# A change to a kernel

A Trainium2 kernel in Tile for eight cores. Each change is traced through the code before it is run; then its result is given, and at the end why.

## The inputs

From the reference program:

~~~python
kernel_name = 'mk_macaron_d1_jaxref_r8_b7d470'
_drawn_inputs = setup_float32
def setup_float32(seed: int=0):
    np.random.seed(seed)
    _w = jnp.asarray
    def _L0_attn_setup():
        import jax, jax.numpy as jnp
        import numpy as np
        B, T, C = (4, 512, 128)
        H = 16
        D = C // H
        W_SCALE = 0.02
        key = jax.random.key(0)
        ks = jax.random.split(key, 9)
        inp = {'x': jax.random.normal(ks[0], (B, T, C), dtype=jnp.float32)}
        for i, nm in enumerate(['q', 'k', 'v', 'o']):
            inp[f'W{nm}'] = jax.random.normal(ks[1 + i], (C, C), dtype=jnp.float32) * W_SCALE
            inp[f'b{nm}'] = jnp.zeros((C,), dtype=jnp.float32)
        return inp
    _L0_attn_in = _L0_attn_setup()
    def _L0_ffn_setup():
        import jax, jax.numpy as jnp
        import numpy as np
        E = 8
        K = 2
        CAP_FACTOR = 1.0
        key = jax.random.key(0)
        k0, k1, k2, k3 = jax.random.split(key, 4)
        B, S, M, H = (4, 256, 128, 512)
        x = jax.random.normal(k0, (B, S, M), jnp.float32)
        wg = jax.random.normal(k1, (M, E), jnp.float32) * 0.02
        w1 = jax.random.normal(k2, (E, M, H), jnp.float32) * 0.02
        b1 = jnp.zeros((E, H), jnp.float32)
        w2 = jax.random.normal(k3, (E, H, M), jnp.float32) * 0.02
        b2 = jnp.zeros((E, M), jnp.float32)
        return {'x': x, 'wg': wg, 'w1': w1, 'b1': b1, 'w2': w2, 'b2': b2}
    _L0_ffn_in = _L0_ffn_setup()
    _d = {'L0_attn_x': _L0_attn_in['x'], 'L0_attn_Wq': _L0_attn_in['Wq'], 'L0_attn_bq': _L0_attn_in['bq'], 'L0_attn_Wk': _L0_attn_in['Wk'], 'L0_attn_bk': _L0_attn_in['bk'], 'L0_attn_Wv': _L0_attn_in['Wv'], 'L0_attn_bv': _L0_attn_in['bv'], 'L0_attn_Wo': _L0_attn_in['Wo'], 'L0_attn_bo': _L0_attn_in['bo'], 'L0_ffn_wg': _L0_ffn_in['wg'], 'L0_ffn_w1': _L0_ffn_in['w1'], 'L0_ffn_b1': _L0_ffn_in['b1'], 'L0_ffn_w2': _L0_ffn_in['w2'], 'L0_ffn_b2': _L0_ffn_in['b2']}
    _x0 = _d['L0_attn_x']
    _d['L0_attn_x'] = jax.random.normal(jax.random.fold_in(jax.random.key(0), 1), (8, 512, 128), dtype=_x0.dtype)
    del _x0
    return _d
def setup_float32(seed=0):
    import zlib
    import numpy as np
    out = dict(_drawn_inputs(seed))
    spreads = {'L0_attn_bq': (0.0, 2.0),
     'L0_attn_bk': (0.0, 2.0),
     'L0_attn_bv': (0.0, 0.369),
     'L0_attn_bo': (0.0, 0.1),
     'L0_ffn_b1': (0.0, 0.381),
     'L0_ffn_b2': (0.0, 0.1)}
    factors = {'L0_attn_Wq': 37.826, 'L0_attn_Wk': 23.844, 'L0_attn_Wv': 8.0}
    for name, (base, spread) in spreads.items():
        noise = np.random.default_rng([zlib.crc32(name.encode()), seed]).standard_normal(out[name].shape)
        drawn = base * np.exp(spread * noise) if base else spread * noise
        out[name] = jnp.asarray(drawn.astype(out[name].dtype))
    for name, factor in factors.items():
        out[name] = (out[name] * factor).astype(out[name].dtype)
    return out
def setup_inputs():
    return {k: jnp.asarray(v).astype(jnp.bfloat16) for k, v in setup_float32(0).items()}
~~~

## The kernel

This version passes the check below.

~~~python
import ml_dtypes
import numpy as np
import concourse.bass as bass
from concourse import mybir
from concourse.kernels.custom_comms.mesh import tile_mesh_allgather_device
BF = mybir.dt.bfloat16
F32 = mybir.dt.float32
ALU = mybir.AluOpType
ACTF = mybir.ActivationFunctionType
AX = mybir.AxisListType
GROUPS = [list(range(8))]
CAP = 1024.0
def input_shard_spec():
    return {"L0_attn_x": (("core_a", "core_b", "hbm"), None, None)}
def bc(ap, axis, n):
    a = ap.unsqueeze(axis)
    shape = list(a.shape)
    shape[axis] = n
    return a.to_broadcast(shape)
def kernel(tc, ins, outs):
    nc = tc.nc
    x, out = ins["L0_attn_x"], outs[0]
    p = np.arange(128)
    ident = np.eye(128)
    lstr = (p[:, None] < p[None, :]).astype(np.float64)
    blk16 = ((p[:, None] // 8) == np.arange(16)[None, :]).astype(np.float64)
    bmask = ((p[:, None] // 8) == (p[None, :] // 8)).astype(np.float64)
    fold = np.eye(128)
    fold[127, :] = -1.0
    fold[:, 127] = 0.0
    ctab = nc.inline_tensor(
        np.concatenate([ident, fold, lstr, bmask, blk16], 1).astype(ml_dtypes.bfloat16), name="ctab"
    )
    lt = np.zeros((8, 8, 128), np.float32)
    for me in range(8):
        lt[me, :me, :] = 1.0
    ltab = nc.inline_tensor(lt.astype(ml_dtypes.bfloat16), name="ltab")
    with (
        tc.sbuf_pool(name="const", bufs=1) as cp,
        tc.sbuf_pool(name="work", bufs=1) as wp,
        tc.sbuf_pool(name="hp", bufs=6) as hp,
        tc.sbuf_pool(name="prp", bufs=4) as prp,
        tc.psum_pool(name="pu", bufs=4) as pu,
        tc.psum_pool(name="py", bufs=2) as py,
        tc.psum_pool(name="pm", bufs=2) as pm,
    ):
        x_bf = cp.tile([128, 4, 128], BF, name="x_bf")
        xr = x[:, :, :].rearrange("b (p j) c -> p (b j) c", p=128)
        ct = cp.tile([128, 528], BF, name="ct")
        wg = cp.tile([128, 8], BF, name="wg")
        w1r = cp.tile([128, 8, 512], BF, name="w1r")
        w1b = cp.tile([128, 6, 512], BF, name="w1b")
        w1 = cp.tile([128, 8, 512], BF, name="w1")
        w2 = cp.tile([128, 8, 4, 128], BF, name="w2")
        wraw = cp.tile([128, 4, 128], BF, name="wraw")
        w1v = ins["L0_ffn_w1"][:, :, :].rearrange("e c h -> c e h")
        w2v = ins["L0_ffn_w2"][:, :, :].rearrange("e (p k) c -> p e k c", k=4)
        nc.sync.dma_start(out=x_bf[:, 0:2, :], in_=xr[:, 0:2, :])
        nc.scalar.dma_start(out=x_bf[:, 2:4, :], in_=xr[:, 2:4, :])
        nc.sync.dma_start(out=ct[:], in_=ctab[:, :])
        nc.scalar.dma_start(out=wg[:], in_=ins["L0_ffn_wg"][:, :])
        nc.gpsimd.dma_start(out=w1[127:128, :, :], in_=ins["L0_ffn_b1"][:, :].unsqueeze(0))
        nc.scalar.preload_act_table_set("natural_log_exp_and_others")
        def load_w1b(a, b):
            src = ins["L0_ffn_w1"][a:b, 127, :].unsqueeze(0).to_broadcast([127, b - a, 512])
            nc.sync.dma_start(out=w1b[0:127, a - 2 : b - 2, :], in_=src)
        def load_w1(a, b):
            nc.sync.dma_start(out=w1r[:, a:b, :], in_=w1v[:, a:b, :])
        load_w1(0, 1)
        load_w1(1, 2)
        idn, fld, lst, bm, b16 = ct[:, 0:128], ct[:, 128:256], ct[:, 256:384], ct[:, 384:512], ct[:, 512:528]
        pid = nc.gpsimd.partition_id()
        lme = cp.tile([8, 128], BF, name="lme")
        nc.gpsimd.dma_start(out=lme[:], in_=ltab[bass.ds(pid, 1), :, :].rearrange("o r p -> (o r) p"))
        b2s = cp.tile([8, 128], BF, name="b2s")
        nc.gpsimd.dma_start(out=b2s[:], in_=ins["L0_ffn_b2"][:, :])
        load_w1(2, 3)
        load_w1b(2, 3)
        nc.sync.dma_start(out=w2[:, 0:2, :, :], in_=w2v[:, 0:2, :, :])
        load_w1(3, 4)
        load_w1b(3, 4)
        load_w1(4, 5)
        load_w1b(4, 5)
        bkv = cp.tile([2, 256], BF, name="bkv")
        nc.gpsimd.memset(bkv[:, 0:128], 1.0)
        nc.gpsimd.memset(bkv[:, 128:256], 0.0)
        bq2 = cp.tile([2, 128], BF, name="bq2")
        nc.gpsimd.memset(bq2[:], 1.0)
        bo = cp.tile([1, 128], BF, name="bo")
        def late_loads():
            nc.vector.memset(w2[0:1, 2, 0, 0:2], 0.0)
            nc.sync.dma_start(out=w2[:, 2:4, :, :], in_=w2v[:, 2:4, :, :])
            load_w1(5, 6)
            load_w1b(5, 6)
            load_w1(6, 8)
            load_w1b(6, 8)
            nc.sync.dma_start(out=w2[:, 4:6, :, :], in_=w2v[:, 4:6, :, :])
            nc.sync.dma_start(out=w2[:, 6:8, :, :], in_=w2v[:, 6:8, :, :])
            for i, n in enumerate("qkvo"):
                nc.sync.dma_start(out=wraw[:, i, :], in_=ins["L0_attn_W" + n][:, :])
            nc.sync.dma_start(out=bkv[0:1, 0:128], in_=ins["L0_attn_bk"][:].unsqueeze(0))
            nc.sync.dma_start(out=bkv[0:1, 128:256], in_=ins["L0_attn_bv"][:].unsqueeze(0))
            nc.sync.dma_start(out=bq2[0:1, :], in_=ins["L0_attn_bq"][:].unsqueeze(0))
            nc.sync.dma_start(out=bo[:], in_=ins["L0_attn_bo"][:].unsqueeze(0))
        junk = cp.tile([128, 512], BF, name="junk")
        nc.vector.memset(junk[:], 1.0)
        one2 = cp.tile([2, 512], BF, name="one2")
        nc.vector.memset(one2[:], 1.0)
        onec = cp.tile([128, 1], BF, name="onec")
        nc.vector.memset(onec[:], 1.0)
        one8 = cp.tile([8, 128], BF, name="one8")
        nc.vector.memset(one8[:], 1.0)
        epsr = cp.tile([1, 8], BF, name="epsr")
        for e in range(8):
            nc.vector.memset(epsr[:, e : e + 1], -1e-7 * e)
        e127 = cp.tile([1, 128], BF, name="e127")
        nc.vector.memset(e127[:], 0.0)
        nc.vector.memset(e127[:, 127:128], 1.0)
        epst = cp.tile([128, 1], F32, name="epst")
        nc.vector.memset(epst[:], 1e-5)
        neg1 = cp.tile([128, 1], F32, name="neg1")
        nc.vector.memset(neg1[:], -1.0)
        H0, H1 = slice(0, 2), slice(2, 4)
        G3, Q2, Q3 = slice(0, 3), slice(2, 3), slice(3, 4)
        UNITS = [(js, e) for js in (H0, Q2, Q3) for e in range(8)]
        xnf = []
        for i in range(2):
            t = wp.tile([128, 4, 128], BF, name="xnf%d" % i)
            nc.vector.memset(t[:, :, 127:128], 1.0)
            xnf.append(t)
        class Norm:
            def __init__(self, xin, xn, tg, ncol):
                self.xin, self.xn, self.tg, self.ncol = xin, xn, tg, ncol
                self.st = wp.tile([128, 4, 6], F32, name="st" + tg)
                self.mv = wp.tile([128, 4, 2], F32, name="mv" + tg)
                self.lg = wp.tile([128, 4], F32, name="lg" + tg)
                self.rs = wp.tile([128, 4], F32, name="rs" + tg)
                self.xt = wp.tile([128, 4, 128], BF, name="xt" + tg)
            def moments(self, js, src=None):
                for j in range(js.start, js.stop):
                    nc.vector.bn_stats(self.st[:, j, :], self.xin[:, j, :] if src is None else src[:, j - js.start, :])
            def scales(self, js):
                for j in range(js.start, js.stop):
                    nc.vector.bn_aggr(self.mv[:, j, :], self.st[:, j, :])
                nc.scalar.activation(self.lg[:, js], self.mv[:, js, 1], ACTF.Ln, bias=epst[:])
                nc.scalar.activation(self.rs[:, js], self.lg[:, js], ACTF.Exp, scale=-0.5)
            def stats(self, js, src=None):
                self.moments(js, src)
                self.scales(js)
            def normalise(self, js, src=None):
                for j in range(js.start, js.stop):
                    x_j = self.xin[:, j, 0 : self.ncol] if src is None else src[:, j - js.start, 0 : self.ncol]
                    nc.vector.tensor_scalar(
                        self.xn[:, j, 0 : self.ncol], x_j,
                        self.mv[:, j, 0:1], self.rs[:, j : j + 1], ALU.subtract, ALU.mult,
                    )
            def transpose(self, js, on_act=False):
                n = js.stop - js.start
                tp = pm.tile([128, n, 128], BF, name="tp", tag="m")
                for j in range(js.start, js.stop):
                    nc.tensor.transpose(tp[:, j - js.start, :], self.xn[:, j, :], idn)
                if on_act:
                    nc.scalar.activation(self.xt[:, js, :], tp[:], ACTF.Copy)
                else:
                    nc.vector.tensor_copy(self.xt[:, js, :], tp[:])
            def apply(self, js, on_act=False):
                self.normalise(js)
                self.transpose(js, on_act)
        class Ffn:
            def __init__(self, xin, nrm, tg, res, pooled):
                self.xin, self.xt, self.tg, self.res = xin, nrm.xt, tg, res
                self.w1k = w1[:].rearrange("c e (p k) -> c e k p", k=4)
                self.hs = {}
                self.pooled = pooled
                self.ys = {}
                self.mx = wp.tile([128, 4, 8], F32, name="mx" + tg)
                self.acc = wp.tile([128, 4, 128], F32, name="acc" + tg)
                self.lps = None
            def logits(self, js, top=True):
                if self.lps is None:
                    self.lps = pm.tile([128, 4, 8], F32, name="lps" + self.tg, tag="m")
                for j in range(js.start, js.stop):
                    nc.tensor.matmul(self.lps[:, j, :], lhsT=self.xt[:, j, :], rhs=wgf[:, 0:8], start=True, stop=False)
                    nc.tensor.matmul(self.lps[:, j, :], lhsT=self.xt[:, j, :], rhs=wgf[:, 8:16], start=False, stop=True)
                if top:
                    self.top2(js)
            def top2(self, js):
                for j in range(js.start, js.stop):
                    nc.vector.max(self.mx[:, j, :], self.lps[:, j, :])
            def counts(self, gate=lambda: None):
                tg, mx = self.tg, self.mx
                M = wp.tile([128, 4, 2, 8], BF, name="M" + tg)
                self.M = M
                nc.vector.tensor_tensor(M[:], bc(self.lps[:], 2, 2), bc(mx[:, :, 0:2], 3, 8), ALU.is_equal)
                Mf = M[:].rearrange("p j k e -> p j (k e)")
                self.Mf = Mf
                cps = pm.tile([1, 2, 16], F32, name="cps", tag="m")
                for i in range(2):
                    nc.tensor.matmul(cps[:], lhsT=onec[:], rhs=Mf[:, 2 * i : 2 * i + 2, :], start=(i == 0), stop=(i == 1))
                cnt = wp.tile([1, 32], BF, name="cnt" + tg)
                nc.vector.tensor_copy(cnt[:], cps[:].rearrange("p i f -> p (i f)"))
                gate()
                every = wp.tile([8, 32], BF, name="every" + tg)
                self.every, self.cnt = every, cnt
                with tc.collective(replica_groups=GROUPS, shared_outs=[every[:]], sems=1) as cc:
                    (recv,) = cc.sems
                    inc = cc.remote_dma_broadcast_einops(
                        every[:], cnt[:], remote_sem=recv, repeat="R p f -> S (R p) f"
                    )
                    cc.wait_inc(recv, inc, acquire=[every[:]])
            def ratio(self):
                tg, mx = self.tg, self.mx
                self.d = wp.tile([128, 4], F32, name="d" + tg)
                self.ex = wp.tile([128, 4], F32, name="ex" + tg)
                nc.vector.tensor_tensor(self.d[:], mx[:, :, 1], mx[:, :, 0], ALU.subtract)
                nc.scalar.activation(self.ex[:], self.d[:], ACTF.Exp)
            def weights(self):
                tg, d, ex = self.tg, self.d, self.ex
                g = wp.tile([128, 4, 2], F32, name="g" + tg)
                nc.vector.tensor_scalar(d[:], ex[:], 1.0, 2.0, ALU.add, ALU.mult)
                nc.vector.reciprocal(g[:, :, 0], d[:])
                nc.vector.tensor_tensor(g[:, :, 1], g[:, :, 0], ex[:], ALU.mult)
                self.MG = wp.tile([128, 4, 2, 8], F32, name="MG" + tg)
                nc.vector.tensor_tensor(self.MG[:], self.M[:], bc(g[:], 3, 8), ALU.mult)
            def positions(self):
                Mf = self.Mf
                self.pos = pm.tile([128, 4, 16], F32, name="pos", tag="m")
                for j in range(4):
                    nc.tensor.matmul(self.pos[:], lhsT=lst, rhs=bc(Mf[:, j, :], 1, 4), start=(j == 0), stop=False)
                for j in range(3):
                    nc.tensor.matmul(self.pos[:, j + 1 : 4, :], lhsT=idn, rhs=bc(Mf[:, j, :], 1, 3 - j), start=False, stop=False)
            def gates(self):
                tg, every, pos = self.tg, self.every, self.pos
                for i in range(2):
                    nc.tensor.matmul(pos[:], lhsT=lme[:], rhs=bc(every[:, 16 * i : 16 * i + 16], 1, 4), start=False, stop=False)
                    nc.tensor.matmul(
                        pos[:, :, 8:16], lhsT=one8[:], rhs=bc(every[:, 16 * i : 16 * i + 8], 1, 4), start=False, stop=(i == 1)
                    )
                V = wp.tile([128, 4, 16], F32, name="V" + tg)
                nc.vector.scalar_tensor_tensor(
                    V[:], pos[:], CAP, self.MG[:].rearrange("p j k e -> p j (k e)"), ALU.is_lt, ALU.mult
                )
                self.G = wp.tile([128, 4, 8], F32, name="G" + tg)
                nc.vector.tensor_tensor(self.G[:], V[:, :, 0:8], V[:, :, 8:16], ALU.add)
                self.Gb = wp.tile([128, 4, 8], BF, name="Gb" + tg)
                nc.vector.tensor_tensor(self.Gb[:], V[:, :, 0:8], V[:, :, 8:16], ALU.add)
            def bias2a(self):
                gtp = pm.tile([8, 4, 128], F32, name="gtp", tag="m")
                for j in range(4):
                    nc.tensor.matmul(gtp[:, j, :], lhsT=self.Gb[:, j, :], rhs=idn, start=True, stop=True)
                self.gt = wp.tile([8, 4, 128], BF, name="gt" + self.tg)
                nc.scalar.activation(self.gt[:], gtp[:], ACTF.Copy)
            def bias2b(self):
                bps = pm.tile([128, 4, 128], F32, name="bps", tag="m")
                for j in range(4):
                    nc.tensor.matmul(bps[:, j, :], lhsT=self.gt[:, j, :], rhs=b2s[:], start=True, stop=True)
                nc.vector.tensor_tensor(self.acc[:, H0, :], bps[:, H0, :], self.acc[:, H0, :], ALU.add)
                nc.vector.tensor_tensor(self.acc[:, H1, :], bps[:, H1, :], self.xin[:, H1, :], ALU.add)
            def up(self, u):
                js, e = UNITS[u]
                n = js.stop - js.start
                h = hp.tile([128, 4, 128 * n], BF, name="h", tag="h")
                self.hs[u] = h
                rhs = self.xt[:, js, :].rearrange("c j t -> c (j t)")
                kk = 4 // n
                for a in range(n):
                    ps = pu.tile([128, kk, 128 * n], F32, name="ups", tag="u")
                    for k in range(kk):
                        nc.tensor.matmul(ps[:, k, :], lhsT=self.w1k[:, e, kk * a + k, :], rhs=rhs, start=True, stop=True)
                    nc.scalar.activation(h[:, kk * a : kk * a + kk, :], ps[:], ACTF.Relu)
            def down(self, u):
                js, e = UNITS[u]
                n = js.stop - js.start
                y = py.tile([128, n, 128], F32, name="y", tag="y")
                self.ys[u] = y
                for j in range(n):
                    for k in range(4):
                        nc.tensor.matmul(
                            y[:, j, :], lhsT=self.hs[u][:, k, 128 * j : 128 * j + 128], rhs=w2[:, e, k, :],
                            start=(k == 0), stop=(k == 3),
                        )
            def combine(self, u):
                js, e = UNITS[u]
                n = js.stop - js.start
                y = self.ys[u]
                if u not in self.pooled:
                    for i in range(n):
                        j = js.start + i
                        nc.vector.scalar_tensor_tensor(
                            (self.res if e == 7 else self.acc)[:, j, :], y[:, i, :], self.G[:, j, e : e + 1],
                            (self.xin if u == 0 else self.acc)[:, j, :], ALU.mult, ALU.add,
                        )
                else:
                    pr = prp.tile([128, n, 128], F32, name="pr", tag="pr")
                    nc.vector.tensor_tensor(pr[:], y[:], bc(self.G[:, js, e], 2, 128), ALU.mult)
                    nc.gpsimd.tensor_tensor(self.acc[:, js, :], self.acc[:, js, :], pr[:], ALU.add)
            def run(self, n0, nd, hook):
                done = 0
                def lower(upto):
                    nonlocal done
                    while done < 24 and done <= upto:
                        if done >= nd:
                            self.down(done)
                        self.combine(done)
                        if done == 2:
                            self.bias2b()
                        hook("down", done)
                        if done == 0:
                            self.bias2a()
                        done += 1
                self.gates()
                for u in range(n0, 24):
                    self.up(u)
                    hook("up", u)
                    lower(min(u - 2 if u < 9 or u > 21 else u - 3, done + 1))
                hook("last", 23)
                lower(23)
        ENG = {mybir.EngineType.SP, mybir.EngineType.PE, mybir.EngineType.Activation, mybir.EngineType.DVE}
        with tc.manual_schedule(engines=ENG):
            def keep_warm(n):
                warm = py.tile([128, 512], F32, name="warm", tag="y")
                for i in range(n):
                    nc.tensor.matmul(warm[:], lhsT=junk[:, 0:128], rhs=junk[:], start=True, stop=True)
            def tick_over(n):
                warm = py.tile([128, 512], F32, name="warm", tag="y")
                for i in range(n):
                    nc.tensor.matmul(warm[:, 0:128], lhsT=junk[:, 0:128], rhs=junk[:, 0:128], start=True, stop=True)
            keep_warm(6)
            n1 = Norm(x_bf, xnf[0], "1", 127)
            n1.stats(H0)
            n1.stats(H1)
            wgp = pu.tile([128, 8], F32, name="wgp", tag="u")
            nc.tensor.matmul(wgp[:], lhsT=e127[:], rhs=epsr[:], start=True, stop=False)
            nc.tensor.matmul(wgp[:], lhsT=fld, rhs=wg[:], start=False, stop=True)
            wgf = cp.tile([128, 16], BF, name="wgf")
            x1 = wp.tile([128, 4, 128], F32, name="x1")
            f1 = Ffn(x_bf, n1, "1", x1, (1, 2, 3, 4, 5))
            def fold_w1(e, on_act):
                wps = pu.tile([128, 512], F32, name="wps", tag="u")
                nc.tensor.matmul(wps[:], lhsT=fld, rhs=w1r[:, e, :], start=True, stop=True)
                if on_act:
                    nc.scalar.activation(w1[0:127, e, :], wps[0:127, :], ACTF.Copy)
                else:
                    nc.vector.tensor_copy(w1[0:127, e, :], wps[0:127, :])
            def sub_w1(e, eng):
                eng.tensor_tensor(w1[0:127, e, :], w1r[0:127, e, :], w1b[0:127, e - 2, :], ALU.subtract)
            n1.normalise(H0)
            nc.vector.tensor_copy(wgf[:, 0:8], wgp[:])
            n1.normalise(H1)
            nc.vector.tensor_tensor(wgf[:, 8:16], wgp[:], wgf[:, 0:8], ALU.subtract)
            fold_w1(0, True)
            n1.transpose(H0)
            n1.transpose(H1)
            fold_w1(1, True)
            f1.logits(H0, False)
            f1.up(0)
            f1.logits(H1, False)
            f1.top2(slice(0, 4))
            sub_w1(2, nc.gpsimd)
            f1.up(1)
            f1.counts(late_loads)
            f1.ratio()
            f1.weights()
            f1.positions()
            f1.down(0)
            f1.up(2)
            f1.down(1)
            sub_w1(3, nc.vector)
            xn2 = wp.tile([128, 4, 128], BF, name="xn2")
            n2 = Norm(x1, xn2, "2", 128)
            xt2 = n2.xt
            fq = wp.tile([128, 512], BF, name="fq")
            eq = wp.tile([128, 512], F32, name="eq")
            rq = wp.tile([128, 512], F32, name="rq")
            fk = wp.tile([128, 4, 128], BF, name="fk")
            ek = wp.tile([128, 4, 128], F32, name="ek")
            rk = wp.tile([128, 4, 128], F32, name="rk")
            vv = wp.tile([128, 4, 144], BF, name="vv")
            nc.gpsimd.memset(vv[:, :, 128:144], 1.0)
            wt = cp.tile([128, 4, 128], BF, name="wt")
            def prep_attn():
                wps = pm.tile([128, 4, 128], BF, name="wtp", tag="m")
                for i in range(4):
                    nc.tensor.transpose(wps[:, i, :], wraw[:, i, :], idn)
                nc.scalar.activation(wt[:], wps[:], ACTF.Copy)
            kq = {}
            def project(js, pools):
                n = js.stop - js.start
                kp, vp, qp = (p.tile([128, n, 128], F32, name="kvq", tag=t) for p, t in pools)
                for i in range(n):
                    nc.tensor.matmul(kp[:, i, :], lhsT=one2[:, 0:128], rhs=bkv[:, 0:128], start=(i == 0), stop=False)
                    nc.tensor.matmul(vp[:, i, :], lhsT=one2[:, 0:128], rhs=bkv[:, 128:256], start=(i == 0), stop=False)
                nc.tensor.matmul(qp[:], lhsT=bq2[:], rhs=one2[:, 0 : 128 * n], start=True, stop=False)
                kq[js.start] = kp, vp, qp[:].rearrange("c j t -> c (j t)")
            def project2(js):
                kp, vp, qp = kq[js.start]
                for w, y in ((1, kp), (2, vp)):
                    for j in range(js.start, js.stop):
                        nc.tensor.matmul(
                            y[:, j - js.start, :], lhsT=xt2[:, j, :], rhs=wt[:, w, :], start=False, stop=(j == js.stop - 1)
                        )
                nc.tensor.matmul(qp, lhsT=wt[:, 0, :], rhs=xt2[:, js, :].rearrange("c j t -> c (j t)"), start=False, stop=True)
            def phi_k1(js):
                kp, vp, qp = kq[js.start]
                nc.vector.tensor_scalar(rk[:, js, :], kp[:], 1.0, None, ALU.min)
            def phi_ke(js):
                nc.scalar.activation(ek[:, js, :], rk[:, js, :], ACTF.Exp, bias=neg1[:])
            def phi_k2(js):
                nc.vector.tensor_tensor(fk[:, js, :], ek[:, js, :], kq[js.start][0][:], ALU.max)
            def copy_v(js):
                nc.scalar.activation(vv[:, js, 0:128], kq[js.start][1][:], ACTF.Copy)
            def phi_q1(js):
                ts = slice(128 * js.start, 128 * js.stop)
                nc.vector.tensor_scalar(rq[:, ts], kq[js.start][2], 1.0, None, ALU.min)
            def phi_qe(js):
                ts = slice(128 * js.start, 128 * js.stop)
                nc.scalar.activation(eq[:, ts], rq[:, ts], ACTF.Exp, bias=neg1[:])
            def phi_q2(js):
                ts = slice(128 * js.start, 128 * js.stop)
                nc.vector.tensor_tensor(fq[:, ts], eq[:, ts], kq[js.start][2], ALU.max)
            spun = {}
            def spin(n):
                if "t" not in spun:
                    spun["t"] = pm.tile([128, 512], F32, name="spun", tag="m")
                for i in range(n):
                    nc.tensor.matmul(spun["t"][:, 0:128], lhsT=junk[:, 0:128], rhs=junk[:, 0:128], start=True, stop=True)
            x1h = wp.tile([128, 4, 128], BF, name="x1h")
            x1l = wp.tile([128, 4, 128], BF, name="x1l")
            def split(js):
                nc.gpsimd.tensor_copy(x1h[:, js, :], x1[:, js, :])
                nc.gpsimd.tensor_tensor(x1l[:, js, :], x1[:, js, :], x1h[:, js, :], ALU.subtract)
            def hook1(what, u):
                if what == "up":
                    if 3 <= u <= 6:
                        sub_w1(u + 1, nc.vector)
                    if u == 8:
                        prep_attn()
                    if u == 11:
                        n2.scales(H0)
                    if u == 13:
                        n2.normalise(H0)
                    if u == 15:
                        n2.transpose(H0)
                    if u == 19:
                        n2.scales(Q2)
                    if u == 21:
                        n2.normalise(Q2)
                    if u == 23:
                        n2.transpose(Q2)
                elif what == "down":
                    if u == 7:
                        n2.moments(H0)
                        split(H0)
                    if u == 15:
                        n2.moments(Q2)
                        split(Q2)
                else:
                    project(G3, ((pu, "u"), (pu, "u"), (pu, "u")))
            aps = {}
            def out_bias(js):
                aps[js.start] = py.tile([128, 2, 128], F32, name="aps", tag="y")
                y = aps[js.start][:]
                nc.tensor.matmul(y, lhsT=idn, rhs=x1h[:, js, :], start=True, stop=False)
                nc.tensor.matmul(y, lhsT=idn, rhs=x1l[:, js, :], start=False, stop=False)
                for i in range(2):
                    nc.tensor.matmul(y[:, i, :], lhsT=one2[0:1, 0:128], rhs=bo[:], start=False, stop=False)
            f1.run(3, 2, hook1)
            n2.moments(Q3)
            project2(G3)
            n2.scales(Q3)
            phi_k1(G3)
            phi_ke(G3)
            spin(10)
            out_bias(H0)
            n2.normalise(Q3)
            n2.transpose(Q3, True)
            split(Q3)
            phi_q1(G3)
            phi_qe(G3)
            phi_k2(G3)
            copy_v(G3)
            project(Q3, ((pm, "m"), (pu, "u"), (pu, "u")))
            spin(2)
            project2(Q3)
            phi_k1(Q3)
            phi_ke(Q3)
            copy_v(Q3)
            phi_q2(G3)
            phi_k2(Q3)
            phi_q1(Q3)
            phi_qe(Q3)
            out_bias(H1)
            spin(6)
            kv = pm.tile([128, 144], F32, name="kv", tag="m")
            for j in range(4):
                nc.tensor.matmul(kv[:], lhsT=fk[:, j, :], rhs=vv[:, j, :], start=(j == 0), stop=(j == 3))
            kvm = wp.tile([128, 144], BF, name="kvm")
            nc.vector.tensor_tensor(kvm[:], kv[:], ct[:, 384:528], ALU.mult)
            phi_q2(Q3)
            spin(4)
            o = wp.tile([128, 4, 128], BF, name="o")
            den = wp.tile([128, 4, 16], F32, name="den")
            rden = wp.tile([128, 4, 16], F32, name="rden")
            ot = wp.tile([128, 4, 128], BF, name="ot")
            x2 = wp.tile([128, 4, 128], F32, name="x2")
            n3 = Norm(x2, xnf[1], "3", 127)
            x3 = wp.tile([128, 4, 128], BF, name="x3")
            f2 = Ffn(x2, n3, "3", x3, ())
            nps = {}
            def numden(js):
                nps[js.start] = pu.tile([128, 2, 144], F32, name="nps", tag="u")
                for i in range(2):
                    j = js.start + i
                    nc.tensor.matmul(
                        nps[js.start][:, i, :], lhsT=fq[:, 128 * j : 128 * j + 128], rhs=kvm[:],
                        start=True, stop=True,
                    )
            def divide(js):
                np_ = nps[js.start]
                nc.vector.tensor_scalar(den[:, js, :], np_[:, :, 128:144], 1e-6, None, ALU.max)
                nc.vector.reciprocal(rden[:, js, :], den[:, js, :])
                nc.vector.tensor_tensor(
                    o[:, js, :].rearrange("p j (h e) -> p j h e", h=16),
                    np_[:, :, 0:128].rearrange("p j (h e) -> p j h e", h=16),
                    bc(rden[:, js, :], 3, 8),
                    ALU.mult,
                )
            def turn(js):
                otp = pm.tile([128, 2, 128], BF, name="otp", tag="m")
                for i in range(2):
                    nc.tensor.transpose(otp[:, i, :], o[:, js.start + i, :], idn)
                nc.scalar.activation(ot[:, js, :], otp[:], ACTF.Copy)
            def out_proj(js):
                for i in range(2):
                    nc.tensor.matmul(
                        aps[js.start][:, i, :], lhsT=ot[:, js.start + i, :], rhs=wt[:, 3, :], start=False, stop=(i == 1)
                    )
            def keep_x2(js):
                nc.scalar.activation(x2[:, js, :], aps[js.start][:], ACTF.Copy)
            numden(H0)
            numden(H1)
            divide(H0)
            spin(8)
            turn(H0)
            divide(H1)
            spin(5)
            out_proj(H0)
            turn(H1)
            n3.stats(H0, aps[0])
            spin(4)
            out_proj(H1)
            n3.moments(H1, aps[2])
            n3.normalise(H0, aps[0])
            spin(10)
            n3.transpose(H0, True)
            n3.scales(H1)
            spin(4)
            f2.logits(H0)
            f2.up(0)
            keep_x2(H0)
            n3.normalise(H1, aps[2])
            f2.up(1)
            n3.transpose(H1)
            f2.logits(H1)
            keep_x2(H1)
            f2.up(2)
            f2.counts()
            f2.ratio()
            f2.weights()
            f2.positions()
            f2.down(0)
            spun.clear()
            ov = out[:, :, :].rearrange("r (p j) c -> p r j c", p=128)
            def send(js):
                n = js.stop - js.start
                got = cp.tile([128, 8, 128 * n], BF, name="got%d" % js.start)
                tile_mesh_allgather_device(
                    tc, got[:], x3[:, js, :].rearrange("p j c -> p (j c)"), "R p f -> S p R f", replica_groups=GROUPS
                )
                nc.sync.dma_start(out=ov[:, :, js, :], in_=got[:].rearrange("p r (j c) -> p r j c", j=n))
            def hook2(what, u):
                if what == "down" and u == 7:
                    send(H0)
                if what == "down" and u == 15:
                    send(Q2)
            f2.run(3, 1, hook2)
            send(Q3)
~~~

## The check

Each version is built for the chip and then run in the instruction-level simulator with its race detector on. The run must end, and the outputs must be finite and agree with the reference within bounds. A version can fail by a data race, a semaphore race, a deadlock, NaN or inf, wrong values, a read of memory that it has not written, or a refusal by the build. The simulator fills memory that was never written with NaN and refuses most reads of bytes that still belong to an earlier tile. Tile gives a tile its slot at its first write; tiles of one tag take their slots in the order in which the code first writes them, while other ready work may be reordered; a deadlock over slots is found when the kernel is built.

## Change 1, to the kernel above

~~~diff
--- before.py
+++ after.py
@@ -49,7 +49,7 @@
         ct = cp.tile([128, 528], BF, name="ct")
         wg = cp.tile([128, 8], BF, name="wg")
         w1r = cp.tile([128, 8, 512], BF, name="w1r")
-        w1b = cp.tile([128, 6, 512], BF, name="w1b")
+        w1b = cp.tile([128, 8, 512], BF, name="w1b")
         w1 = cp.tile([128, 8, 512], BF, name="w1")
         w2 = cp.tile([128, 8, 4, 128], BF, name="w2")
         wraw = cp.tile([128, 4, 128], BF, name="wraw")
@@ -61,9 +61,9 @@
         nc.scalar.dma_start(out=wg[:], in_=ins["L0_ffn_wg"][:, :])
         nc.gpsimd.dma_start(out=w1[127:128, :, :], in_=ins["L0_ffn_b1"][:, :].unsqueeze(0))
         nc.scalar.preload_act_table_set("natural_log_exp_and_others")
-        def load_w1b(a, b):
-            src = ins["L0_ffn_w1"][a:b, 127, :].unsqueeze(0).to_broadcast([127, b - a, 512])
-            nc.sync.dma_start(out=w1b[0:127, a - 2 : b - 2, :], in_=src)
+        def load_w1b(e):
+            src = ins["L0_ffn_w1"][e, 127, :].unsqueeze(0).to_broadcast([127, 512])
+            nc.sync.dma_start(out=w1b[0:127, e, :], in_=src)
         def load_w1(a, b):
             nc.sync.dma_start(out=w1r[:, a:b, :], in_=w1v[:, a:b, :])
         load_w1(0, 1)
@@ -75,12 +75,12 @@
         b2s = cp.tile([8, 128], BF, name="b2s")
         nc.gpsimd.dma_start(out=b2s[:], in_=ins["L0_ffn_b2"][:, :])
         load_w1(2, 3)
-        load_w1b(2, 3)
+        load_w1b(2)
+        load_w1(3, 4)
         nc.sync.dma_start(out=w2[:, 0:2, :, :], in_=w2v[:, 0:2, :, :])
-        load_w1(3, 4)
-        load_w1b(3, 4)
         load_w1(4, 5)
-        load_w1b(4, 5)
+        load_w1b(4)
+        nc.sync.dma_start(out=w2[:, 2:3, :, :], in_=w2v[:, 2:3, :, :])
         bkv = cp.tile([2, 256], BF, name="bkv")
         nc.gpsimd.memset(bkv[:, 0:128], 1.0)
         nc.gpsimd.memset(bkv[:, 128:256], 0.0)
@@ -88,13 +88,16 @@
         nc.gpsimd.memset(bq2[:], 1.0)
         bo = cp.tile([1, 128], BF, name="bo")
         def late_loads():
-            nc.vector.memset(w2[0:1, 2, 0, 0:2], 0.0)
-            nc.sync.dma_start(out=w2[:, 2:4, :, :], in_=w2v[:, 2:4, :, :])
+            nc.vector.memset(w1r[0:1, 5, 0:2], 0.0)
             load_w1(5, 6)
-            load_w1b(5, 6)
-            load_w1(6, 8)
-            load_w1b(6, 8)
-            nc.sync.dma_start(out=w2[:, 4:6, :, :], in_=w2v[:, 4:6, :, :])
+            load_w1b(5)
+            nc.sync.dma_start(out=w2[:, 3:4, :, :], in_=w2v[:, 3:4, :, :])
+            load_w1(6, 7)
+            load_w1b(6)
+            nc.sync.dma_start(out=w2[:, 4:5, :, :], in_=w2v[:, 4:5, :, :])
+            load_w1(7, 8)
+            load_w1b(7)
+            nc.sync.dma_start(out=w2[:, 5:6, :, :], in_=w2v[:, 5:6, :, :])
             nc.sync.dma_start(out=w2[:, 6:8, :, :], in_=w2v[:, 6:8, :, :])
             for i, n in enumerate("qkvo"):
                 nc.sync.dma_start(out=wraw[:, i, :], in_=ins["L0_attn_W" + n][:, :])
@@ -191,15 +194,17 @@
                 tg, mx = self.tg, self.mx
                 M = wp.tile([128, 4, 2, 8], BF, name="M" + tg)
                 self.M = M
+                self.d = wp.tile([128, 4], F32, name="d" + tg)
                 nc.vector.tensor_tensor(M[:], bc(self.lps[:], 2, 2), bc(mx[:, :, 0:2], 3, 8), ALU.is_equal)
                 Mf = M[:].rearrange("p j k e -> p j (k e)")
                 self.Mf = Mf
+                gate()
+                nc.vector.tensor_tensor(self.d[:], mx[:, :, 1], mx[:, :, 0], ALU.subtract)
                 cps = pm.tile([1, 2, 16], F32, name="cps", tag="m")
                 for i in range(2):
                     nc.tensor.matmul(cps[:], lhsT=onec[:], rhs=Mf[:, 2 * i : 2 * i + 2, :], start=(i == 0), stop=(i == 1))
                 cnt = wp.tile([1, 32], BF, name="cnt" + tg)
                 nc.vector.tensor_copy(cnt[:], cps[:].rearrange("p i f -> p (i f)"))
-                gate()
                 every = wp.tile([8, 32], BF, name="every" + tg)
                 self.every, self.cnt = every, cnt
                 with tc.collective(replica_groups=GROUPS, shared_outs=[every[:]], sems=1) as cc:
@@ -210,9 +215,7 @@
                     cc.wait_inc(recv, inc, acquire=[every[:]])
             def ratio(self):
                 tg, mx = self.tg, self.mx
-                self.d = wp.tile([128, 4], F32, name="d" + tg)
                 self.ex = wp.tile([128, 4], F32, name="ex" + tg)
-                nc.vector.tensor_tensor(self.d[:], mx[:, :, 1], mx[:, :, 0], ALU.subtract)
                 nc.scalar.activation(self.ex[:], self.d[:], ACTF.Exp)
             def weights(self):
                 tg, d, ex = self.tg, self.d, self.ex
@@ -335,15 +338,15 @@
             wgf = cp.tile([128, 16], BF, name="wgf")
             x1 = wp.tile([128, 4, 128], F32, name="x1")
             f1 = Ffn(x_bf, n1, "1", x1, (1, 2, 3, 4, 5))
-            def fold_w1(e, on_act):
-                wps = pu.tile([128, 512], F32, name="wps", tag="u")
+            def fold_w1(e, on_act, pool=pu, tag="u"):
+                wps = pool.tile([128, 512], F32, name="wps", tag=tag)
                 nc.tensor.matmul(wps[:], lhsT=fld, rhs=w1r[:, e, :], start=True, stop=True)
                 if on_act:
                     nc.scalar.activation(w1[0:127, e, :], wps[0:127, :], ACTF.Copy)
                 else:
                     nc.vector.tensor_copy(w1[0:127, e, :], wps[0:127, :])
             def sub_w1(e, eng):
-                eng.tensor_tensor(w1[0:127, e, :], w1r[0:127, e, :], w1b[0:127, e - 2, :], ALU.subtract)
+                eng.tensor_tensor(w1[0:127, e, :], w1r[0:127, e, :], w1b[0:127, e, :], ALU.subtract)
             n1.normalise(H0)
             nc.vector.tensor_copy(wgf[:, 0:8], wgp[:])
             n1.normalise(H1)
@@ -351,21 +354,22 @@
             fold_w1(0, True)
             n1.transpose(H0)
             n1.transpose(H1)
-            fold_w1(1, True)
+            fold_w1(1, False)
+            sub_w1(2, nc.gpsimd)
             f1.logits(H0, False)
             f1.up(0)
             f1.logits(H1, False)
             f1.top2(slice(0, 4))
-            sub_w1(2, nc.gpsimd)
             f1.up(1)
             f1.counts(late_loads)
+            fold_w1(3, False, py, "y")
+            sub_w1(4, nc.gpsimd)
             f1.ratio()
             f1.weights()
             f1.positions()
+            f1.up(2)
             f1.down(0)
-            f1.up(2)
             f1.down(1)
-            sub_w1(3, nc.vector)
             xn2 = wp.tile([128, 4, 128], BF, name="xn2")
             n2 = Norm(x1, xn2, "2", 128)
             xt2 = n2.xt
@@ -431,7 +435,7 @@
                 nc.gpsimd.tensor_tensor(x1l[:, js, :], x1[:, js, :], x1h[:, js, :], ALU.subtract)
             def hook1(what, u):
                 if what == "up":
-                    if 3 <= u <= 6:
+                    if 4 <= u <= 6:
                         sub_w1(u + 1, nc.vector)
                     if u == 8:
                         prep_attn()
@@ -562,10 +566,10 @@
             f2.up(1)
             n3.transpose(H1)
             f2.logits(H1)
+            f2.counts()
+            f2.ratio()
             keep_x2(H1)
             f2.up(2)
-            f2.counts()
-            f2.ratio()
             f2.weights()
             f2.positions()
             f2.down(0)
~~~

### Trace

**Step 1. Hunks in order.**
- `w1b` grows from 6 to 8 expert planes, in pool `const`.
- `load_w1b(e)` loads one plane at index `e` instead of `a - 2`.
- Early loads: w1b plane 3 is dropped, `w2[:, 2:3]` is added, order is altered.
- `late_loads`: the gate memset moves from `w2[0:1, 2, 0, 0:2]` to `w1r[0:1, 5, 0:2]`; w1, w1b and w2 arrive in single planes.
- `counts`: `self.d` is created there; `gate()` and the subtract move ahead of `cps`. `ratio` loses both lines.
- `fold_w1` takes a pool and tag; `sub_w1` indexes `w1b[.., e, ..]`.
- Prologue: expert 1's fold copy goes to DVE; `sub_w1(2)` moves earlier; expert 3 is folded through `py`/"y"; expert 4 is subtracted on GpSimd; `up(2)` precedes `down(0)`.
- `hook1`: the range becomes `4 <= u <= 6`.
- Second FFN: `counts` and `ratio` move before `keep_x2(H1)` and `up(2)`.

**Step 2. Space and shape of w1b.**
Growth is 2 × 512 × 2 = 2048 bytes per partition. The largest tiles (`w1r`, `w1b`, `w1`, `w2`) are 8 KiB each and `hp` is 12 KiB, far from 208 KiB.
`ins["L0_ffn_w1"][e, 127, :]` is [512]; unsqueezed it is [1, 512], broadcast to [127, 512]. The destination `w1b[0:127, e, :]` is [127, 512]. Only the source repeats, which the Trainium skill's DMA page allows; the destination names each element once.

**Step 3. Does every expert have rows 0 to 126 of `w1` before `up` reads them?**
- e=0, 1: `fold_w1`. e=2: `sub_w1(2, nc.gpsimd)`, planes from `load_w1(2, 3)` and `load_w1b(2)`.
- e=3: `fold_w1(3, False, py, "y")`, needing only `w1r[:, 3, :]`, from `load_w1(3, 4)`.
- e=4: `sub_w1(4, nc.gpsimd)`, planes from `load_w1(4, 5)` and `load_w1b(4)`.
- e=5, 6, 7: `hook1("up", u)` at u=4, 5, 6 calls `sub_w1(u + 1, nc.vector)`, one trip before `up(u + 1)`.

Planes 0, 1 and 3 of `w1b` stay unwritten. The only reader is `w1b[0:127, e, :]` with e in {2, 4, 5, 6, 7}, so no NaN is read. Row 127 comes from the b1 DMA; both forms write `0:127` only.

**Step 4. Is the fold of expert 3 the same value as the subtraction?**
`fold[127, :] = -1` with identity elsewhere gives output row m = w1[m] − w1[127] in fp32 PSUM, rounded to bf16 by the copy. The subtraction gives the same difference rounded to bf16. Operands of the matmul are bf16 and the output is one 2 KiB bank. The values agree.

**Step 5. Is w2 complete?**
Early: 0:2 and 2:3. Late: 3:4, 4:5, 5:6, 6:8. All eight planes are covered once. `w1r`: 0 to 4 early; 5:6, 6:7, 7:8 late. Complete.

**Step 6. Can the moved gate lock SP?**
SP is kept in written order. `load_w1(5, 6)` overwrites the memset's bytes and waits for DVE. The memset follows `M` on DVE, which needs `lps`, hence logits, `wgf` and x. None of those needs a late load. The loads needed after it by fold 3 and sub 4 were issued before `late_loads` on SP. Even if dependencies covered the whole of `w1r`, the memset would wait only on early loads, on folds 0 and 1 and on sub 2, whose sources are early loads. The gate sits on an acyclic path, and real data replaces the two zeros before `sub_w1(5, nc.vector)`.

**Step 7. Tag "u" in the prologue (4 slots).**
`wgp` slot 0, `wps` for e=0 slot 1, `wps` for e=1 slot 2, `up(0)` slots 3 and 0, `up(1)` slots 1 and 2, `up(2)` slots 3 and 0.
Slot 0 reuse needs both `wgf` reads; these are on DVE before the transposes' copies. `up(1)` needs the expert 1 copy, now on DVE: it follows the two `xt` copies and precedes `top2`. Could that copy wait on something behind it on PE? Its matmul is ahead of `logits(H0)` in PE order, so no. `up(2)` needs Relus of `up(0)`, already in ACT's order.

**Step 8. Tag "y" (2 slots).**
First writes: `warm`, `wps` for e=3, `y` of `down(0)`, `y` of `down(1)`.
`warm` has only PE writes and is freed before `down(0)`. `down(1)` takes the `wps` slot, freed by DVE's `tensor_copy(w1[0:127, 3, :], ..)`. DVE holds that copy after the `cnt` copy and before `weights`. Its matmul stands on PE after `cps` and before `positions`, needing only a slot and an early load. So when PE reaches `down(1)`, nothing DVE needs for the copy lies behind it. The next "y" is `down(2)` in `run`: `u=5` gives `lower(min(2, ..))` after `combine(0)` and `combine(1)` were written. No ring forms.

**Step 9. Tag "m".**
`tp`, `tp`, `lps`, `cps`, `pos`: the order is unchanged. `pos` needs `lps` released; its last reader is the `M` compare. The moved subtract reads `mx`, not `lps`.

**Step 10. `d` across engines.**
DVE writes `d` in `counts`, ACT reads it in `ratio`, DVE overwrites it in `weights` with a function of `ex`, which is ACT's result from `d`. The overwrite is therefore ordered behind the read by data as well. `mx` is complete: `top2(slice(0, 4))` in the first FFN, `logits(.., top=True)` per half in the second.

**Step 11. GpSimd queue.**
`sub_w1(2)` and `sub_w1(4)` are SBUF-only elementwise, legal on GpSimd, each core working on its own partitions. Sub 4 is written after the collective. Should it stand behind a receive wait, `up(4)` is behind `gates` on PE, which needs `every` anyway; should it stand ahead of the send, it needs only early loads. Which engine `wait_inc` uses is not printed, but neither position makes a cycle. Remote sends depend on `cnt`, not on sub 4.

**Step 12. `up(2)` before `down(0)`.**
`hp` has 6 slots; h0, h1, h2 coexist. `up(2)` waits for GpSimd's sub 2, which waits only for DMAs. `down(0)` reads `hs[0]` and w2 plane 0, both independent of the swap.

**Step 13. Second FFN.**
PE: `logits(H1)`, `cps`, `up(2)`, `positions`, `down(0)`. ACT: Relus of `up(1)`, Exp of `ex`, `keep_x2(H1)`, Relus of `up(2)`. DVE: xt copy, `top2`, `M`, `d`, `cnt`, `weights`.
Exp waits for `d`, from logits already ahead on PE. `keep_x2(H1)` frees `aps[2]` before `down(1)` wants it; `down(0)` takes the slot freed by `keep_x2(H0)`. `x2[:, H1]` is first read by `bias2b` at done == 2, well later. `cps` needs the slot of `tp`, freed by a DVE copy ahead of `top2`. No cycle and no early read appears.

**Step 14. Weighing.**
No fault was found. The riskiest new access is the expert 3 fold through `py`; it is closed by `nc.vector.tensor_copy(w1[0:127, e, :], wps[0:127, :])`, which precedes everything that reuses the slot or reads plane 3. What remains is doubt about the unprinted collective's placement. The forecast is that the version should pass.

Verdict before the run: it passes the check (chance of passing: 90 in 100).

### Result

The version passed the check.

## Why change 1 passed

A near version was refused by the build:

~~~text
ValueError: I-229 (InstTensorCopy): ins[0], tensor 'wps_227', is in PSUM, which the Pool engine (nc.gpsimd) cannot read or write, and the compiler refuses it. Issue this instruction on nc.vector or nc.scalar, or give it a tensor in SBUF
~~~

From that version to this one (the hunks that bear on the fault; 3 others are left out):

~~~diff
--- before.py
+++ after.py
@@ -62,7 +62,7 @@
         nc.gpsimd.dma_start(out=w1[127:128, :, :], in_=ins["L0_ffn_b1"][:, :].unsqueeze(0))
         nc.scalar.preload_act_table_set("natural_log_exp_and_others")
-        def load_w1b(a, b):
-            src = ins["L0_ffn_w1"][a:b, 127, :].unsqueeze(0).to_broadcast([127, b - a, 512])
-            nc.sync.dma_start(out=w1b[0:127, a - 5 : b - 5, :], in_=src)
+        def load_w1b(e):
+            src = ins["L0_ffn_w1"][e, 127, :].unsqueeze(0).to_broadcast([127, 512])
+            nc.sync.dma_start(out=w1b[0:127, e, :], in_=src)
         def load_w1(a, b):
             nc.sync.dma_start(out=w1r[:, a:b, :], in_=w1v[:, a:b, :])
@@ -76,9 +76,10 @@
         nc.gpsimd.dma_start(out=b2s[:], in_=ins["L0_ffn_b2"][:, :])
         load_w1(2, 3)
+        load_w1b(2)
         load_w1(3, 4)
         nc.sync.dma_start(out=w2[:, 0:2, :, :], in_=w2v[:, 0:2, :, :])
         load_w1(4, 5)
+        load_w1b(4)
         nc.sync.dma_start(out=w2[:, 2:3, :, :], in_=w2v[:, 2:3, :, :])
-        nc.sync.dma_start(out=w2[:, 3:4, :, :], in_=w2v[:, 3:4, :, :])
         bkv = cp.tile([2, 256], BF, name="bkv")
         nc.gpsimd.memset(bkv[:, 0:128], 1.0)
@@ -343,7 +345,7 @@
                     nc.scalar.activation(w1[0:127, e, :], wps[0:127, :], ACTF.Copy)
                 else:
-                    nc.gpsimd.tensor_copy(w1[0:127, e, :], wps[0:127, :])
+                    nc.vector.tensor_copy(w1[0:127, e, :], wps[0:127, :])
             def sub_w1(e, eng):
-                eng.tensor_tensor(w1[0:127, e, :], w1r[0:127, e, :], w1b[0:127, e - 5, :], ALU.subtract)
+                eng.tensor_tensor(w1[0:127, e, :], w1r[0:127, e, :], w1b[0:127, e, :], ALU.subtract)
             n1.normalise(H0)
             nc.vector.tensor_copy(wgf[:, 0:8], wgp[:])
@@ -354,12 +356,13 @@
             n1.transpose(H1)
             fold_w1(1, False)
+            sub_w1(2, nc.gpsimd)
             f1.logits(H0, False)
             f1.up(0)
             f1.logits(H1, False)
             f1.top2(slice(0, 4))
-            fold_w1(2, False, py, "y")
             f1.up(1)
             f1.counts(late_loads)
             fold_w1(3, False, py, "y")
+            sub_w1(4, nc.gpsimd)
             f1.ratio()
             f1.weights()
~~~

The place most easily broken is the engine that copies a folded weight out of PSUM. `fold_w1(1, False)` and `fold_w1(3, False, py, "y")` take the else branch, whose source `wps` is a PSUM tile from `pu` or `py`. The line that keeps this right is `nc.vector.tensor_copy(w1[0:127, e, :], wps[0:127, :])`. VectorE may read PSUM; the Trainium skill's PSUM page says GpSimd cannot.

The near version had `nc.gpsimd.tensor_copy(w1[0:127, e, :], wps[0:127, :])` there. The build refused it, naming 'wps_227' and the Pool engine.

In forming the folded weights GpSimd still relieves the other engines, but only through `sub_w1(2, nc.gpsimd)` and `sub_w1(4, nc.gpsimd)`. Their operands `w1r`, `w1b` and `w1` are all SBUF tiles. That needs rows of `w1b` for experts 2 and 4, which `load_w1b(2)` and `load_w1b(4)` supply under the same index `e` that `sub_w1` reads. Planes 0, 1 and 3 stay unwritten and no line reads them.

On a chip. No chip run of this version is shown, and a pass in the simulator leaves that open.

The trace in hindsight. The forecast was right. Step 11 checks the GpSimd operands, and steps 3 and 8 check the sources and the copy of the folded planes; the trace never states that a GpSimd fold copy would be refused.

Step 8 is false in "`u=5` gives `lower(min(2, ..))`". For `u < 9` the code uses `u - 2`, so `u=3` writes `combine(0)` and `combine(1)`, and `u=4` gives `lower(min(2, 3))`, which writes `down(2)`. The order that the step relies on still holds. Step 1 is loose in saying that `w2` arrives in single planes in `late_loads`: its last load, `w2[:, 6:8, :, :]`, still brings two, as step 5 lists. The slot numbers of step 7 hold if slots rotate.

Step 11 left the engine of `wait_inc` open; by default it executes nothing and holds no engine, so `wait_inc` itself does not put sub 4 behind a receive wait. The pass settles the slot doubts for the build.

To carry over. When a change moves work onto GpSimd, check that no operand of the moved instruction is in PSUM, and that a new SBUF source is loaded for exactly the indices then read.
